# A change to a kernel

A Trainium2 kernel in raw Bass. Each change is traced through the code before it is run; then its result is given, and at the end why.

## The inputs

From the reference program:

~~~python
kernel_name = 'mk_adj_resnorm_d4_adj_r2_9ef2d0'
~~~

The reference program's inputs, by name, type and shape:

~~~text
x: float32 [5120, 64]
adj: float32 [5120, 5120]
L0_gnn_W_u: float32 [64, 64]
L0_gnn_diag_u: float32 [2048]
L0_gnn_par_u: float32 [2]
L0_gnn_W_i: float32 [64, 64]
L0_gnn_diag_i: float32 [3072]
L0_gnn_par_i: float32 [2]
L0_gnn_ln_gamma: float32 [64]
L0_gnn_ln_beta: float32 [64]
L1_gnn_W: float32 [64, 64]
L1_gnn_b: float32 [64]
L2_gnn_t: float32 [1]
L3_gnn_weight: float32 [64, 64]
L3_gnn_bias: float32 [64]
~~~

## The kernel

This version passes the check below. Parts that the changes do not touch are left out, as marked.

~~~python
from contextlib import ExitStack
import concourse.bass as bass
from concourse import mybir
P = 128
F32 = mybir.dt.float32
F32R = mybir.dt.float32r
BF16 = mybir.dt.bfloat16
I16 = mybir.dt.int16
FP8 = mybir.dt.float8e4
U8 = mybir.dt.uint8
ALU = mybir.AluOpType
ACT = mybir.ActivationFunctionType
AX_X = mybir.AxisListType.X
BANK = 512
LN_EPS = 1e-5
F_CONST, B_CONST, R_CONST = 1.0, 0.1, 0.01
MAX_NEIGH = 100
STEP = 128.0
W_UNIT = 2.0 ** (127 - MAX_NEIGH)
def resnorm_kernel(nc, x, adj, W_u, diag_u, par_u, W_i, diag_i, par_i, gamma, beta, W1, b1, W3, b3, out):
    N, F = x.shape
    K = N // P
    JP = 2
    PW = JP * P
    NP = N // PW
    KU = diag_u.shape[0] // P
    GK = 4
    NG = K // GK
    NS = K // 2
    BACK = 4
    SQRT_SLOT = 8
    P2_SLOT = NS // 2
    NB = 5
    KB = K // NB
    RW = KB * P
    MS = RW // PW
# ... lines 37 to 40 left out
    mask_d = nc.dram_tensor("mask_t", [NP, NB, P, JP * RW], U8, kind="Internal").ap()
    ctx = ExitStack()
    with ctx:
        def sb(name, shape, dt=F32):
            return ctx.enter_context(nc.sbuf_tensor(name, shape, dt))
        def sem(name):
            return ctx.enter_context(nc.semaphore(name))
        xa = sb("xa", [P, K, F])
        xb = sb("xb", [P, K, F])
# ... lines 50 to 52 left out
        mask = nat[:, :, :].rearrange("p k c -> p (k c)").bitcast(FP8).rearrange("p (j r) -> p j r", j=K)
        hT = sb("hT", [P, NB * BANK])
        mstage = [hT[:, m * BANK:(m + 1) * BANK].bitcast(FP8) for m in range(NB)]
        xT = [sb(f"xT{i}", [P, KB // 2, P]) for i in range(2)]
        hg = [sb(f"hg{i}", [P, KB, F]) for i in range(2)]
        junk = sb("junk", [P, KB, F])
# ... lines 59 to 62 left out
        wr = [[sb(f"wr{c}{i}", [P, BANK], F32R) for i in range(2)] for c in range(2)]
        wbits = [[at[0][:, 0, (2 * c + i) * BANK:(2 * c + i) * BANK + BANK // 2].bitcast(I16) for i in range(2)]
                 for c in range(2)]
        W2 = sb("W2", [P, 4, P])
        ident = sb("ident", [P, P])
        center = sb("center", [P, P])
        upto = sb("upto", [P, P], BF16)
        rest = sb("rest", [P, P], BF16)
        rows = sb("rows", [P, 4, F])
        par = sb("par", [P, 4])
# ... lines 73 to 75 left out
        dinv = sb("dinv", [P, K])
        sm = sb("sm", [P, 7, K])
        hacc = ctx.enter_context(nc.psum_tensor("hacc", [P, NB * BANK], F32))
        tacc = ctx.enter_context(nc.psum_tensor("tacc", [P, BANK], F32))
        turn = [ctx.enter_context(nc.psum_tensor(f"turn{i}", [P, BANK], F32)) for i in range(2)]
        in_small = sem("in_small")
        made_zero = sem("made_zero")
        consts = sem("consts")
# ... lines 84 to 97 left out
        cen_ready = sem("cen_ready")
        sq_ready = sem("sq_ready")
# ... lines 100 to 102 left out
        chain = sem("chain")
        hT_ready = [sem(f"hT_ready{s}") for s in range(2)]
        h_back = [sem(f"h_back{s}") for s in range(2)]
        h_read = [sem(f"h_read{s}") for s in range(2)]
        x_ready = [sem(f"x_ready{s}") for s in range(3)]
        xt_done = [sem(f"xt_done{s}") for s in range(3)]
        xT_ready = [sem(f"xT_ready{s}") for s in range(3)]
        xw_done = [sem(f"xw_done{s}") for s in range(3)]
        v_ready = [sem(f"v_ready{s}") for s in range(3)]
        dg_done = sem("dg_done")
        cnt_done = sem("cnt_done")
        bits_ready = [sem(f"bits_ready{c}") for c in range(2)]
        w_ready = [sem(f"w_ready{c}") for c in range(2)]
        w_used = sem("w_used")
        oT_ready = [sem(f"oT_ready{c}") for c in range(2)]
        o_back = sem("o_back")
        y_ready = sem("y_ready")
        passed = {nc.sync: sem("passed_sp"), nc.tensor: sem("passed_pe")}
        NVARS0, NVARS1 = 1 + 2 * NB, NP + NB
        cnt = [hacc[:, b * BANK:(b + 1) * BANK] for b in (4, 3)]
        acc = [hacc[:, b * BANK:(b + 1) * BANK] for b in (2, 1)]
        FINISH, FSTEPS, FROOT = 4, 8, 5
        def order(s):
            return list(range(NB)) if s == 0 else list(range(NB - 1, -1, -1))
        block = ctx.enter_context(nc.Block())
        def wait_alone(eng, semaphore, value):
            eng.wait_ge(semaphore, value)
            eng.sem_inc(passed[eng], 1)
        @block.sync
        def _(sp):
            sp.dma_start(xa[:, :, :], x_d).then_inc(in_small, 16)
            sp.dma_start(dg[0:KU, :], diag_u.rearrange("(k p) -> k p", p=P)).then_inc(in_small, 16)
            sp.dma_start(dg[KU:K, :], diag_i.rearrange("(k p) -> k p", p=P)).then_inc(in_small, 16)
            for i, v in enumerate((par_u, par_i)):
                sp.dma_start(par[:, 2 * i:2 * i + 2], v.rearrange("(a n) -> a n", a=1).broadcast_to([P, 2])).then_inc(in_small, 16)
            for i, v in enumerate((gamma, beta, b1, b3)):
                sp.dma_start(rows[:, i, :], v.rearrange("(a n) -> a n", a=1).broadcast_to([P, F])).then_inc(in_small, 16)
            sp.wait_ge(made_zero, 1)
            for i, w in enumerate((W_u, W_i, W1, W3)):
                for h in range(2):
                    sp.dma_start(W2[h * F:(h + 1) * F, i, h * F:(h + 1) * F], w).then_inc(in_small, 16)
            def load(column, grp):
                sp.dma_start(nat[:, GK * grp:GK * (grp + 1), :],
                             adj_d[:, GK * grp:GK * (grp + 1), bass.ds(column, PW)]).then_inc(nat_in[grp], 16)
            def store_mask(p, m):
                sp.dma_start(mask_d[bass.ds(p, 1), m, :, :].rearrange("a p c -> p (a c)"),
                             mstage[m].bitcast(U8)).then_inc(mask_out[m], 16)
            def load_group(s, p, grp, column):
                sp.wait_ge(nat_used[s], p * NG + grp + 1)
                load(column, grp)
# ... lines 153 to 168 left out
            def load_mask(r, q):
                lo = NP - 4 * (q + 1)
                sp.dma_start(mask.bitcast(U8)[:, 2 * lo:2 * lo + 8, :].rearrange("p (n j) r -> p n (j r)", j=JP),
                             mask_d[lo:lo + 4, bass.ds(r, 1), :, :].rearrange("n a p c -> p (n a) c")).then_inc(mask_in[q], 16)
# ... lines 173 to 186 left out
        def _(pool):
# ... lines 188 to 193 left out
            pool.affine_select(out=ident[:, :], in_=ident[:, :], compare_op=ALU.not_equal, fill=1.0,
                               base=0, pattern=[[-1, P]], channel_multiplier=1).then_inc(consts, 1)
            pool.affine_select(out=upto[:, :], in_=upto[:, :], compare_op=ALU.is_ge, fill=0.0,
                               base=0, pattern=[[-1, P]], channel_multiplier=1).then_inc(consts, 1)
            pool.affine_select(out=rest[:, :], in_=rest[:, :], compare_op=ALU.is_ge, fill=0.0,
                               base=0, pattern=[[1, P]], channel_multiplier=-1).then_inc(consts, 1)
            pool.wait_ge(consts, 7)
            pool.memset(center[0:F, F:P], 0.0).then_inc(consts, 1)
            pool.memset(center[F:P, 0:F], 0.0).then_inc(consts, 1)
            pool.wait_ge(consts, 9)
            pool.affine_select(out=center[:, :], in_=center[:, :], compare_op=ALU.not_equal, fill=1.0 - 1.0 / F,
                               base=0, pattern=[[-1, P]], channel_multiplier=1).then_inc(consts, 1)
            pool.affine_select(out=upto[:, :], in_=upto[:, :], compare_op=ALU.not_equal, fill=STEP * MAX_NEIGH,
                               base=0, pattern=[[-1, P]], channel_multiplier=1).then_inc(consts, 1)
            pool.affine_select(out=rest[:, :], in_=rest[:, :], compare_op=ALU.not_equal,
                               fill=-STEP * (MAX_NEIGH + 1),
                               base=0, pattern=[[-1, P]], channel_multiplier=1).then_inc(consts, 1)
            pool.wait_ge(x_ready[0], NB)
            pool.tensor_scalar(xb[:, :, :], xa[:, :, :], 2.0, None, ALU.mult).then_inc(u_ready, 1)
            pool.wait_ge(u_ready, 1)
            pool.tensor_tensor(xb[:, :, :], xb[:, :, :],
                               rows[:, 1, :].rearrange("p (a f) -> p a f", a=1).broadcast_to([P, K, F]),
                               ALU.add).then_inc(u_ready, 1)
            pool.wait_ge(xt_done[2], NB)
            pool.tensor_tensor(xb[:, :, :], xb[:, :, :],
                               rows[:, 3, :].rearrange("p (a f) -> p a f", a=1).broadcast_to([P, K, F]),
                               ALU.add).then_inc(xb3_ready, 1)
        @block.tensor
        def _(pe):
            mm = nc.tensor.matmul
            def turned(dst, src):
                return mm(dst, src, ident[0:src.shape[0], 0:src.shape[0]], start=True, stop=True, is_transpose=True)
            def project(n, i, b, src, weight):
                pe.wait_ge(x_ready[n], NB if n == 0 else i + 1)
                for q in range(KB // 2):
                    k = b * KB + 2 * q
                    last = turned(hacc[:, b * BANK + q * P:b * BANK + (q + 1) * P], src[:, k:k + 2, :].rearrange("p k f -> p (k f)"))
                last.then_inc(xt_done[n], 1)
                pe.wait_ge(xT_ready[n], i + 1)
                for q in range(KB // 2):
                    last = mm(hacc[:, b * BANK + q * P:b * BANK + (q + 1) * P], xT[i % 2][:, q, :],
                              W2[:, weight, :], start=True, stop=True)
                last.then_inc(xw_done[n], 1)
            def first_product(s, p, k):
                h = k % 2
                return mm(tacc[h * F:(h + 1) * F, 0:PW], ez[:, k, :], nat[:, k, :],
                          start=(k < 2), stop=(k >= K - 2), skip_group_check=True)
            def second_product(s, which, n, first, last_panel=False):
                c, j = n // JP, n % JP
                for h in range(2):
                    last = mm(hacc[h * F:(h + 1) * F, c * BANK:(c + 1) * BANK], tv[which][:, j, :],
                              at[which][:, j, (2 * c + h) * BANK:(2 * c + h + 1) * BANK],
                              start=(first and j == 0), stop=(last_panel and j == JP - 1), skip_group_check=True)
                return last
            def buf(s, par_):
                return par_ if s == 0 else 1 - par_
            def back(s, p, par_):
                pe.wait_ge(tT_ready[s], p)
                for j in range(JP):
                    last = turned(turn[(par_ + BACK) % 2][:, j * P:(j + 1) * P], tT[:, j * P:(j + 1) * P])
                last.then_inc(back_done[s], 1)
            def slot(s, p, par_, q, first, transposes, second_first):
                idx = q + (q >= BACK)
                if q == BACK and not first:
                    if transposes:
                        pe.wait_ge(at_ready[s], p * NS + BACK - 2 + 1)
                    back(s, p, par_)
                if q % 2 == 0:
                    pe.wait_ge(nat_in[q // 2], 16 * (p + 1) if s == 0 else 16 * (p + NP))
                if transposes:
                    if idx == BACK + 2 and not first:
                        pe.wait_ge(back_read[s], p)
                    elif idx == BACK + 2:
                        pe.wait_ge(at_ready[s], BACK - 2 + 1)
                    elif not (first and q < 2):
                        prev = p * NS + (q - 2 if q < BACK or q > BACK + 1 else q - 1)
                        pe.wait_ge(at_ready[s], prev + 1)
                    bank = turn[(par_ + idx) % 2]
                    for kk in range(2):
                        for j in range(JP):
                            last = turned(bank[:, j * PW + kk * P:j * PW + (kk + 1) * P],
                                          nat[:, 2 * q + kk, j * P:(j + 1) * P])
                    last.then_inc(tr_done[s], 1)
                if first and q % (KB // 2) == 0:
                    pe.wait_ge(v_ready[s], q // (KB // 2) + 1)
                if q == 0 and not first:
                    pe.wait_ge(tT_ready[s], p)
                for kk in range(2):
                    last = first_product(s, p, 2 * q + kk)
                if q % 2 == 1:
                    last.then_inc(nat_used[s], 1)
                if q == P2_SLOT and not first:
                    pe.wait_ge(tv_ready[s], p)
                if q >= P2_SLOT and not first:
                    second_product(s, (buf(s, par_) + 1) % 2, q - P2_SLOT, second_first)
            def panel(s, p, par_, transposes=True, second_first=False):
                for q in range(NS):
                    slot(s, p, par_, q, False, transposes, second_first)
            def panels(s):
                panel(s, 1, 1, s == 0, True)
                if s == 1:
                    pe.sem_inc(tr_done[s], 2 * NS)
                with pe.Fori(1, NP // 2) as h:
                    panel(s, 2 * h, 0)
                    panel(s, 2 * h + 1, 1)
                pe.wait_ge(at_ready[s], NP * NS)
                back(s, NP, 0)
                pe.wait_ge(tv_ready[s], NP)
                banks = order(s)
                for i, c in enumerate(banks):
                    for j in range(JP):
                        last = second_product(s, buf(s, 1), c * JP + j, False, True)
                    last.then_inc(bank_done[s], 1)
                    if i in (1, 2):
                        turn_group(s, i - 1)
            def turn_group(s, i):
                c = order(s)[i]
                pe.wait_ge(hT_ready[s], i + 1)
                if i >= 2:
                    pe.wait_ge(h_read[s], i - 1)
                for q in range(4):
                    src = hT[:, c * BANK + q * P:c * BANK + (q + 1) * P]
                    dst = turn[i % 2][:, q * P:(q + 1) * P]
                    last = mm(dst, src, center[:, :], start=True, stop=True) if s == 0 else turned(dst, src)
                last.then_inc(h_back[s], 1)
            pe.wait_ge(in_small, 16 * 17)
            pe.wait_ge(consts, 12)
            turned(tacc[:, 0:K], dg[:, :]).then_inc(dg_done, 1)
            for b in range(NB):
                project(0, b, b, xa, 0 if b * KB < KU else 1)
            for q in range(NS):
                slot(0, 0, 0, q, True, True, False)
            panels(0)
# ... lines 327 to 339 left out
                project(2, i, order(1)[i], xb, 3)
            def weigh(r, n):
                for c in range(2):
                    pe.wait_ge(w_ready[c], r * K + n + 1)
                    last = mm(acc[c], s2[:, K - 1 - n, :], wr[c][n % 2][:, :], start=(n == 0), stop=(n == K - 1),
                              skip_group_check=True)
                last.then_inc(w_used, 1)
            def turn_out(r):
                for c in range(2):
                    pe.wait_ge(oT_ready[c], r + 1)
                    for q in range(4):
                        last = turned(turn[c][:, q * P:(q + 1) * P], hT[:, c * BANK + q * P:c * BANK + (q + 1) * P])
                    last.then_inc(o_back, 1)
            def row_group(r, first):
                for n in range(K):
                    j = K - 1 - n
                    if n % 8 == 0:
                        wait_alone(pe, mask_in[n // 8], r * 16 + 16)
                    for c in range(2):
                        mm(cnt[c], upto[:, :], mask[:, j, c * BANK:(c + 1) * BANK], start=(n == 0),
                           stop=False, skip_group_check=True).then_inc(cnt_done, 1)
                    if n == 1 and not first:
                        turn_out(r - 1)
                    if n == 1 and first:
                        pe.wait_ge(v_ready[2], NB)
                    if n > 0:
                        weigh(r, n - 1)
                    for c in range(2):
                        wait_alone(pe, bits_ready[c], r * K + n + 1)
                        if n < K - 1:
                            mm(cnt[c], rest[:, :], mask[:, j, c * BANK:(c + 1) * BANK], start=False,
                               stop=False, skip_group_check=True)
                weigh(r, K - 1)
            pe.wait_ge(v_ready[2], 2)
            row_group(0, True)
            with pe.Fori(1, NB) as r:
# ... lines 376 to 378 left out
        def _(act):
            copy = ACT.Copy
            def root(i, at_, n):
                act.wait_ge(var_ready, i + 1)
                nc.scalar.activation(sm[:, 3, at_:at_ + n], sm[:, 2, at_:at_ + n], ACT.Sqrt).then_inc(sd_ready, 1)
            def squares(i, semaphore, value, src, at_):
                act.wait_ge(semaphore, value)
                if i:
                    act.wait_ge(sq_ready, i)
                for k in range(KB):
                    last = nc.scalar.activation(junk[:, k, :], src[:, k, :], ACT.Square,
                                                accum_out=sm[:, 1, at_ + k:at_ + k + 1])
                last.then_inc(sq_ready, 1)
            def project(n, i, b):
                act.wait_ge(xt_done[n], i + 1)
                nc.scalar.activation(xT[i % 2][:, :, :].rearrange("p q i -> p (q i)"),
                                     hacc[:, b * BANK:(b + 1) * BANK], copy).then_inc(xT_ready[n], 1)
            def panel(s, p, par_, first, reused):
                for q in range(NS):
                    idx = q + (q >= BACK)
                    if q == 0 and reused and s == 0:
                        act.wait_ge(mask_made, (p - 1) * NB)
                    act.wait_ge(tr_done[s], p * NS + q + 1)
                    nc.scalar.activation(at[par_ if s == 0 else 1 - par_][:, :, q * PW:(q + 1) * PW],
                                         turn[(par_ + idx) % 2][:, :].rearrange("p (j c) -> p j c", j=JP),
                                         copy).then_inc(at_ready[s], 1)
                    if q == SQRT_SLOT and s == 1 and not first:
                        root(NVARS0 + p - 1, 0, JP)
            def bank_out(s, i):
                c = order(s)[i]
                act.wait_ge(bank_done[s], i + 1)
                nc.scalar.activation(hT[:, c * BANK:(c + 1) * BANK], hacc[:, c * BANK:(c + 1) * BANK],
                                     copy).then_inc(hT_ready[s], 1)
            for b in range(NB):
                project(0, b, b)
# ... lines 414 to 419 left out
            for m in range(NB):
                act.wait_ge(mask_out[m], 16 * NP)
            bank_out(0, 0)
            bank_out(0, 1)
            for t in range(NB + 2):
                if t >= 2:
                    project(1, t - 2, t - 2)
                if 1 <= t <= NB:
                    squares(2 * t - 1, cen_ready, t, hg[(t - 1) % 2], (t - 1) * KB)
                if t < NB:
                    squares(2 * t, h_read[0], t + 1, hg[t % 2], t * KB)
                if 1 <= t <= NB:
                    root(1 + 2 * t - 1, (t - 1) * KB, KB)
                if t < NB:
                    root(1 + 2 * t, t * KB, KB)
                if t + 2 < NB:
                    bank_out(0, t + 2)
            act.wait_ge(mask_made, NP * NB)
            act.sem_inc(at_ready[1], 2 * NS)
            root(NVARS0, 0, JP)
# ... lines 440 to 443 left out
            bank_out(1, 0)
            bank_out(1, 1)
            for t in range(NB + 1):
                if t >= 1:
                    project(2, t - 1, order(1)[t - 1])
                if t < NB:
                    squares(2 * NB + t, cen_ready, NB + t + 1, hg[t % 2], order(1)[t] * KB)
                    root(NVARS0 + NP + t, order(1)[t] * KB, KB)
                if t + 2 < NB:
                    bank_out(1, t + 2)
            def row_group(r, first):
                for n in range(K):
                    act.wait_ge(cnt_done, (r * K + n) * 2 + 1)
                    nc.scalar.activation(wbits[0][n % 2], cnt[0], ACT.Relu).then_inc(bits_ready[0], 1)
                    act.wait_ge(bits_ready[0], r * K + n + 1)
                    nc.scalar.activation(wr[0][n % 2][:, :], wbits[0][n % 2].bitcast(BF16), copy).then_inc(w_ready[0], 1)
                    for c in range(2):
                        if n == FINISH + 16 * c + 2 * FROOT and not first:
                            root(NVARS0 + NVARS1 + 2 * (r - 1) + c, c * KB // 2, KB // 2)
                act.wait_ge(w_used, r * K + K)
                nc.scalar.activation(hT[:, 0:BANK], acc[0], copy).then_inc(oT_ready[0], 1)
            row_group(0, True)
            with act.Fori(1, NB) as r:
# ... lines 467 to 470 left out
        def _(dve):
            V = nc.vector
            done = [0]
            def link(ins):
                done[0] = done[0] + 1
                ins.then_inc(chain, 1)
                dve.wait_ge(chain, done[0])
            def over_f(col, n):
                return col.rearrange("p (n a) -> p n a", a=1).broadcast_to([P, n, F])
            def over_n(row, n):
                return row.rearrange("p (a f) -> p a f", a=1).broadcast_to([P, n, F])
            def inverse_root(i, at_, n):
                v, sd, r0, u = (sm[:, c, at_:at_ + n] for c in (2, 3, 4, 5))
                dve.wait_ge(sd_ready, i + 1)
                link(V.reciprocal(r0, sd))
                link(V.tensor_tensor(u, r0, r0, ALU.mult))
                link(V.tensor_tensor(u, u, v, ALU.mult))
                link(V.tensor_scalar(u, u, -0.5, 1.5, ALU.mult, ALU.add))
                link(V.tensor_tensor(u, u, r0, ALU.mult))
                return u
            def less_mean(src, at_, n):
                mean = sm[:, 0, at_:at_ + n]
                link(V.tensor_reduce(mean, src, AX_X, ALU.add))
                link(V.tensor_scalar(mean, mean, 1.0 / F, None, ALU.mult))
                return V.tensor_tensor(src, src, over_f(mean, n), ALU.subtract)
            def variance(at_, n):
                V.tensor_scalar(sm[:, 2, at_:at_ + n], sm[:, 1, at_:at_ + n], 1.0 / F, LN_EPS,
                                ALU.mult, ALU.add).then_inc(var_ready, 1)
            dve.wait_ge(in_small, 16 * 17)
            link(V.tensor_tensor(sm[:, 6, 0:1], par[:, 0:1], par[:, 1:2], ALU.mult))
            link(V.tensor_tensor(sm[:, 6, 1:2], par[:, 2:3], par[:, 3:4], ALU.mult))
            dve.wait_ge(dg_done, 1)
            link(V.tensor_scalar(g[:, 0:KU], tacc[:, 0:KU], sm[:, 6, 0:1], None, ALU.mult))
            V.tensor_scalar(g[:, KU:K], tacc[:, KU:K], sm[:, 6, 1:2], None, ALU.mult).then_inc(x_ready[0], NB)
            dve.wait_ge(x_ready[0], NB)
            def group(t, b):
                return t[:, b * KB:(b + 1) * KB, :]
            def bank(b):
                return hacc[:, b * BANK:(b + 1) * BANK].rearrange("p (n f) -> p n f", n=KB)
            for b in range(NB):
                dve.wait_ge(xw_done[0], b + 1)
                if b >= 2:
                    dve.wait_ge(v_ready[0], b - 1)
                link(V.tensor_tensor(hg[b % 2][:, :, :], bank(b), over_f(g[:, b * KB:(b + 1) * KB], KB), ALU.mult))
                V.tensor_tensor(group(ez, b), hg[b % 2][:, :, :], group(xa, b), ALU.add).then_inc(v_ready[0], 1)
            def take(s, p):
                dve.wait_ge(nat_used[s], (p + 1) * NG)
                return V.tensor_copy(tT[:, :], tacc[:, 0:PW]).then_inc(tT_ready[s], 1)
            def halves(par_):
                return turn[(par_ + BACK) % 2][:, 0:PW].rearrange("p (j h f) -> p j f h", j=JP, h=2)
            def masks(p, par_, m, first):
                rows_ = slice(m * RW, (m + 1) * RW)
                dve.wait_ge(at_ready[0], p * NS + MS * (m + 1))
                if not first:
                    dve.wait_ge(mask_out[m], p * 16)
                V.tensor_reduce(degp[:, bass.ds(p * JP, JP), m], at[par_][:, :, rows_], AX_X, ALU.add)
                V.tensor_scalar(mstage[m].rearrange("p (j r) -> p j r", j=JP), at[par_][:, :, rows_], 0.0, None,
                                ALU.not_equal, saturate=False).then_inc(mask_made, 1)
            def panel0(p, par_, first):
                if not first:
                    dve.wait_ge(back_done[0], p)
                    V.tensor_reduce(tv[1 - par_][:, :, :], halves(par_), AX_X, ALU.add).then_inc(tv_ready[0], 1)
                for m in range(NB - 1):
                    masks(p, par_, m, first)
                take(0, p)
                masks(p, par_, NB - 1, first)
# ... lines 537 to 541 left out
            dve.wait_ge(back_done[0], NP)
            V.tensor_reduce(tv[1][:, :, :], halves(0), AX_X, ALU.add).then_inc(tv_ready[0], 1)
            dve.wait_ge(mask_made, NP * NB)
            link(V.tensor_reduce(sm[:, 0, :], degp[:, :, :], AX_X, ALU.add))
            link(V.tensor_scalar(sm[:, 0, :], sm[:, 0, :], 1.0, None, ALU.add))
            link(V.tensor_scalar(sm[:, 1, :], sm[:, 0, :], 0.0, None, ALU.is_gt))
            V.tensor_scalar(sm[:, 2, :], sm[:, 0, :], 2.0 ** -100, None, ALU.max).then_inc(var_ready, 1)
            u = inverse_root(0, 0, K)
            link(V.tensor_tensor(dinv[:, :], u, sm[:, 1, :], ALU.mult))
            def turned_group(s, i):
                dve.wait_ge(h_back[s], i + 1)
                return turn[i % 2][:, :].rearrange("p (q h f) -> p h q f", q=4, h=2)
            def by_half(t):
                return t.rearrange("p (h q) f -> p h q f", h=2)
            def first_norm_ends(b):
                w = hg[b % 2][:, :, :]
                u = inverse_root(1 + 2 * b, b * KB, KB)
                link(V.tensor_tensor(w, w, over_f(u, KB), ALU.mult))
                link(V.tensor_tensor(w, w, over_n(rows[:, 0, :], KB), ALU.mult))
                link(V.tensor_tensor(w, w, group(xb, b), ALU.add))
                less_mean(w, b * KB, KB).then_inc(cen_ready, 1)
            def first_norm_starts(b):
                src = turned_group(0, b)
                if b >= 2:
                    dve.wait_ge(x_ready[1], b - 1)
                V.tensor_copy(by_half(hg[b % 2][:, :, :]), src).then_inc(h_read[0], 1)
            def make_z(b):
                dve.wait_ge(xw_done[1], b + 1)
                V.tensor_tensor(group(ez, b), bank(b), over_f(dinv[:, b * KB:(b + 1) * KB], KB),
                                ALU.mult).then_inc(v_ready[1], 1)
            dve.wait_ge(u_ready, 2)
            for t in range(NB + 2):
                if 1 <= t <= NB:
                    first_norm_ends(t - 1)
                if t < NB:
                    first_norm_starts(t)
                if t >= 2:
                    make_z(t - 2)
                if 1 <= t <= NB:
                    dve.wait_ge(sq_ready, 2 * t)
                    variance((t - 1) * KB, KB)
                if t < NB:
                    dve.wait_ge(sq_ready, 2 * t + 1)
                    variance(t * KB, KB)
                if 1 <= t <= NB:
                    b = t - 1
                    u = inverse_root(2 + 2 * b, b * KB, KB)
                    V.tensor_tensor(group(xb, b), hg[b % 2][:, :, :], over_f(u, KB), ALU.mult).then_inc(x_ready[1], 1)
            def x2_of(p, par_, column_block):
                y, sq = cy, cc
                dve.wait_ge(back_done[1], p)
                blk = bass.ds(column_block, JP)
                V.tensor_reduce(y, halves(par_), AX_X, ALU.add).then_inc(back_read[1], 1)
                dve.wait_ge(back_read[1], p)
                link(V.tensor_tensor(y, y, ez[:, blk, :], ALU.add))
                link(V.tensor_tensor(y, y, over_f(dinv[:, blk], JP), ALU.mult))
                link(V.tensor_tensor(y, y, over_n(rows[:, 2, :], JP), ALU.add))
                link(V.scalar_tensor_tensor(y, y, 0.0, xb[:, blk, :], ALU.max, ALU.add))
                link(less_mean(y, 0, JP))
                link(V.tensor_tensor(sq, y, y, ALU.mult))
                link(V.tensor_reduce(sm[:, 1, 0:JP], sq, AX_X, ALU.add))
                variance(0, JP)
                u = inverse_root(NVARS0 + p - 1, 0, JP)
                dst = tv[par_][:, :, :]
                V.tensor_tensor(dst, y, over_f(u, JP), ALU.mult).then_inc(tv_ready[1], 1)
                dve.wait_ge(tv_ready[1], p)
                V.tensor_copy(xa[:, blk, :], dst)
                link(V.tensor_scalar(sq, dst, -B_CONST, F_CONST, ALU.mult, ALU.add))
                link(V.tensor_tensor(xb[:, blk, :], sq, dst, ALU.add))
            X2_LINKS = 4 + 3 + 2 + 5 + 2
            take(1, 0)
            x2_of(1, 1, (NP - 1) * JP)
            take(1, 1)
# ... lines 615 to 627 left out
            def x3_starts(i):
# ... lines 629 to 631 left out
                src = turned_group(1, i)
                if i >= 2:
                    dve.wait_ge(x_ready[2], i - 1)
                V.tensor_tensor(by_half(w), src, by_half(group(xa, b)), ALU.mult).then_inc(h_read[1], 1)
                dve.wait_ge(h_read[1], i + 1)
                link(V.tensor_reduce(outer, w, AX_X, ALU.add))
                link(V.tensor_scalar(outer, outer, R_CONST, None, ALU.mult))
                link(V.tensor_tensor(w, group(xb, b), over_f(outer, KB), ALU.subtract))
                less_mean(w, b * KB, KB).then_inc(cen_ready, 1)
            def x3_ends(i):
                b = order(1)[i]
                u = inverse_root(NVARS0 + NP + i, b * KB, KB)
                V.tensor_tensor(group(xb, b), hg[i % 2][:, :, :], over_f(u, KB), ALU.mult).then_inc(x_ready[2], 1)
            def make_s(i):
                b = order(1)[i]
                dve.wait_ge(xw_done[2], i + 1)
                high, low = group(s2, b)[:, :, 0:F], group(s2, b)[:, :, F:2 * F]
                link(V.tensor_scalar(high, bank(b), W_UNIT, None, ALU.mult))
                V.scalar_tensor_tensor(low, bank(b), W_UNIT, high.bitcast(F32), ALU.mult, ALU.subtract).then_inc(v_ready[2], 1)
            for t in range(NB + 1):
                if t >= 1:
# ... lines 653 to 657 left out
                if t < NB:
                    dve.wait_ge(sq_ready, 2 * NB + t + 1)
                    variance(order(1)[t] * KB, KB)
            HK = KB // 2
            def finish(r, c, i):
# ... lines 663 to 682 left out
                elif i == 7:
                    V.tensor_tensor(xa[:, blk, :], o, over_f(sm[:, 5, c * HK:(c + 1) * HK], HK),
                                    ALU.mult).then_inc(y_ready, 1)
                    dve.wait_ge(y_ready, r * 2 + c + 1)
            FINISH_LINKS = 2 * (1 + 1 + 2 + 1 + 1 + 1 + 5)
            def row_group(r, first):
                for n in range(K):
                    dve.wait_ge(cnt_done, (r * K + n) * 2 + 2)
                    V.tensor_scalar(wbits[1][n % 2], cnt[1], 0.0, None, ALU.max).then_inc(bits_ready[1], 1)
                    dve.wait_ge(bits_ready[1], r * K + n + 1)
                    V.tensor_copy(wr[1][n % 2][:, :], wbits[1][n % 2].bitcast(BF16)).then_inc(w_ready[1], 1)
                    for c in range(2):
                        i, odd = divmod(n - FINISH - 16 * c, 2)
                        if not first and not odd and 0 <= i < FSTEPS:
                            finish(r - 1, c, i)
                dve.wait_ge(w_used, r * K + K)
                V.tensor_copy(hT[:, BANK:2 * BANK], acc[1]).then_inc(oT_ready[1], 1)
            row_group(0, True)
            dve.wait_ge(xb3_ready, 1)
# ... lines 702 to 709 left out
_INS = ['x', 'adj', 'L0_gnn_W_u', 'L0_gnn_diag_u', 'L0_gnn_par_u', 'L0_gnn_W_i', 'L0_gnn_diag_i', 'L0_gnn_par_i',
        'L0_gnn_ln_gamma', 'L0_gnn_ln_beta', 'L1_gnn_W', 'L1_gnn_b', 'L3_gnn_weight', 'L3_gnn_bias']
def kernel(**inputs):
# ... lines 713 to 718 left out
    for name in _INS:
        a = _np.ascontiguousarray(inputs[name])
        arrays[f"in_{name}"] = a
        args.append(nc.dram_tensor(f"in_{name}", a.shape, _mybir.dt.from_np(a.dtype), kind="ExternalInput").ap())
    shape = inputs['x'].shape
    args.append(nc.dram_tensor("out_x", shape, F32, kind="ExternalOutput").ap())
# ... lines 725 to 728 left out
~~~

## The check

Each version is built for the chip and then run in the instruction-level simulator with its race detector on. The run must end, and the outputs must be finite and agree with the reference within bounds. A version can fail by a data race, a semaphore race, a deadlock, NaN or inf, wrong values, a read of memory that it has not written, or a refusal by the build. The simulator fills memory that was never written with NaN and refuses most reads of bytes that still belong to an earlier tile.

## Change 1, to the kernel above

~~~diff
--- before.py
+++ after.py
@@ -66,6 +66,7 @@
         W2 = sb("W2", [P, 4, P])
         ident = sb("ident", [P, P])
         center = sb("center", [P, P])
+        centerg = sb("centerg", [P, P])
         upto = sb("upto", [P, P], BF16)
         rest = sb("rest", [P, P], BF16)
         rows = sb("rows", [P, 4, F])
@@ -103,7 +104,9 @@
         chain = sem("chain")
         hT_ready = [sem(f"hT_ready{s}") for s in range(2)]
         h_back = [sem(f"h_back{s}") for s in range(2)]
-        h_read = [sem(f"h_read{s}") for s in range(2)]
+        h_read = sem("h_read")
+        hg_back = sem("hg_back")
+        centerg_ready = sem("centerg_ready")
         x_ready = [sem(f"x_ready{s}") for s in range(3)]
         xt_done = [sem(f"xt_done{s}") for s in range(3)]
         xT_ready = [sem(f"xT_ready{s}") for s in range(3)]
@@ -111,14 +114,14 @@
         v_ready = [sem(f"v_ready{s}") for s in range(3)]
         dg_done = sem("dg_done")
         cnt_done = sem("cnt_done")
-        bits_ready = [sem(f"bits_ready{c}") for c in range(2)]
-        w_ready = [sem(f"w_ready{c}") for c in range(2)]
+        bits_ready = sem("bits_ready")
+        w_ready = sem("w_ready")
         w_used = sem("w_used")
         oT_ready = [sem(f"oT_ready{c}") for c in range(2)]
         o_back = sem("o_back")
         y_ready = sem("y_ready")
         passed = {nc.sync: sem("passed_sp"), nc.tensor: sem("passed_pe")}
-        NVARS0, NVARS1 = 1 + 2 * NB, NP + NB
+        NVARS0, NVARS1 = 1 + NB + 1, NP + NB
         cnt = [hacc[:, b * BANK:(b + 1) * BANK] for b in (4, 3)]
         acc = [hacc[:, b * BANK:(b + 1) * BANK] for b in (2, 1)]
         FINISH, FSTEPS, FROOT = 4, 8, 5
@@ -224,11 +227,15 @@
             def turned(dst, src):
                 return mm(dst, src, ident[0:src.shape[0], 0:src.shape[0]], start=True, stop=True, is_transpose=True)
             def project(n, i, b, src, weight):
+                turn_x(n, i, b, src)
+                project_x(n, i, b, weight)
+            def turn_x(n, i, b, src):
                 pe.wait_ge(x_ready[n], NB if n == 0 else i + 1)
                 for q in range(KB // 2):
                     k = b * KB + 2 * q
                     last = turned(hacc[:, b * BANK + q * P:b * BANK + (q + 1) * P], src[:, k:k + 2, :].rearrange("p k f -> p (k f)"))
                 last.then_inc(xt_done[n], 1)
+            def project_x(n, i, b, weight):
                 pe.wait_ge(xT_ready[n], i + 1)
                 for q in range(KB // 2):
                     last = mm(hacc[:, b * BANK + q * P:b * BANK + (q + 1) * P], xT[i % 2][:, q, :],
@@ -310,17 +317,26 @@
                 c = order(s)[i]
                 pe.wait_ge(hT_ready[s], i + 1)
                 if i >= 2:
-                    pe.wait_ge(h_read[s], i - 1)
+                    pe.wait_ge(*((sq_ready, 2 * (i - 2) + 1) if s == 0 else (h_read, i - 1)))
                 for q in range(4):
                     src = hT[:, c * BANK + q * P:c * BANK + (q + 1) * P]
                     dst = turn[i % 2][:, q * P:(q + 1) * P]
                     last = mm(dst, src, center[:, :], start=True, stop=True) if s == 0 else turned(dst, src)
                 last.then_inc(h_back[s], 1)
+                if s == 0:
+                    for q in range(4):
+                        last = mm(hacc[:, c * BANK + q * P:c * BANK + (q + 1) * P],
+                                  hT[:, c * BANK + q * P:c * BANK + (q + 1) * P], centerg[:, :], start=True, stop=True)
+                    last.then_inc(hg_back, 1)
             pe.wait_ge(in_small, 16 * 17)
             pe.wait_ge(consts, 12)
             turned(tacc[:, 0:K], dg[:, :]).then_inc(dg_done, 1)
+            turn_x(0, 0, 0, xa)
             for b in range(NB):
-                project(0, b, b, xa, 0 if b * KB < KU else 1)
+                if b + 1 < NB:
+                    turn_x(0, b + 1, b + 1, xa)
+                project_x(0, b, b, 0 if b * KB < KU else 1)
+            pe.wait_ge(centerg_ready, 1)
             for q in range(NS):
                 slot(0, 0, 0, q, True, True, False)
             panels(0)
@@ -340,7 +356,7 @@
                 project(2, i, order(1)[i], xb, 3)
             def weigh(r, n):
                 for c in range(2):
-                    pe.wait_ge(w_ready[c], r * K + n + 1)
+                    pe.wait_ge(w_ready, (r * K + n) * 2 + c + 1)
                     last = mm(acc[c], s2[:, K - 1 - n, :], wr[c][n % 2][:, :], start=(n == 0), stop=(n == K - 1),
                               skip_group_check=True)
                 last.then_inc(w_used, 1)
@@ -356,19 +372,19 @@
                     if n % 8 == 0:
                         wait_alone(pe, mask_in[n // 8], r * 16 + 16)
                     for c in range(2):
-                        mm(cnt[c], upto[:, :], mask[:, j, c * BANK:(c + 1) * BANK], start=(n == 0),
-                           stop=False, skip_group_check=True).then_inc(cnt_done, 1)
+                        cols = slice(c * BANK, (c + 1) * BANK)
+                        if n > 0:
+                            wait_alone(pe, bits_ready, (r * K + n - 1) * 2 + c + 1)
+                            mm(cnt[c], rest[:, :], mask[:, j + 1, cols], start=False, stop=False,
+                               skip_group_check=True)
+                        mm(cnt[c], upto[:, :], mask[:, j, cols], start=(n == 0), stop=False,
+                           skip_group_check=True).then_inc(cnt_done, 1)
                     if n == 1 and not first:
                         turn_out(r - 1)
                     if n == 1 and first:
                         pe.wait_ge(v_ready[2], NB)
                     if n > 0:
                         weigh(r, n - 1)
-                    for c in range(2):
-                        wait_alone(pe, bits_ready[c], r * K + n + 1)
-                        if n < K - 1:
-                            mm(cnt[c], rest[:, :], mask[:, j, c * BANK:(c + 1) * BANK], start=False,
-                               stop=False, skip_group_check=True)
                 weigh(r, K - 1)
             pe.wait_ge(v_ready[2], 2)
             row_group(0, True)
@@ -386,11 +402,14 @@
                 if i:
                     act.wait_ge(sq_ready, i)
                 for k in range(KB):
-                    last = nc.scalar.activation(junk[:, k, :], src[:, k, :], ACT.Square,
+                    last = nc.scalar.activation(junk[:, k, :],
+                                                src[:, k, :] if len(src.shape) == 3 else src[:, k // 4, k % 4, :], ACT.Square,
                                                 accum_out=sm[:, 1, at_ + k:at_ + k + 1])
                 last.then_inc(sq_ready, 1)
             def project(n, i, b):
                 act.wait_ge(xt_done[n], i + 1)
+                if n == 0 and i >= 2:
+                    act.wait_ge(xw_done[0], i - 1)
                 nc.scalar.activation(xT[i % 2][:, :, :].rearrange("p q i -> p (q i)"),
                                      hacc[:, b * BANK:(b + 1) * BANK], copy).then_inc(xT_ready[n], 1)
             def panel(s, p, par_, first, reused):
@@ -422,18 +441,17 @@
             bank_out(0, 0)
             bank_out(0, 1)
             for t in range(NB + 2):
+                if t + 2 < NB:
+                    bank_out(0, t + 2)
+                if t < NB:
+                    squares(2 * t, h_back[0], t + 1,
+                            turn[t % 2][:, :].rearrange("p (q h f) -> p h q f", q=4, h=2), t * KB)
                 if t >= 2:
                     project(1, t - 2, t - 2)
                 if 1 <= t <= NB:
                     squares(2 * t - 1, cen_ready, t, hg[(t - 1) % 2], (t - 1) * KB)
-                if t < NB:
-                    squares(2 * t, h_read[0], t + 1, hg[t % 2], t * KB)
-                if 1 <= t <= NB:
-                    root(1 + 2 * t - 1, (t - 1) * KB, KB)
-                if t < NB:
-                    root(1 + 2 * t, t * KB, KB)
-                if t + 2 < NB:
-                    bank_out(0, t + 2)
+                if t <= NB:
+                    root(1 + t, max(t - 1, 0) * KB, (1 if t in (0, NB) else 2) * KB)
             act.wait_ge(mask_made, NP * NB)
             act.sem_inc(at_ready[1], 2 * NS)
             root(NVARS0, 0, JP)
@@ -444,19 +462,18 @@
             bank_out(1, 0)
             bank_out(1, 1)
             for t in range(NB + 1):
+                if t + 2 < NB:
+                    bank_out(1, t + 2)
                 if t >= 1:
                     project(2, t - 1, order(1)[t - 1])
                 if t < NB:
                     squares(2 * NB + t, cen_ready, NB + t + 1, hg[t % 2], order(1)[t] * KB)
                     root(NVARS0 + NP + t, order(1)[t] * KB, KB)
-                if t + 2 < NB:
-                    bank_out(1, t + 2)
             def row_group(r, first):
                 for n in range(K):
-                    act.wait_ge(cnt_done, (r * K + n) * 2 + 1)
-                    nc.scalar.activation(wbits[0][n % 2], cnt[0], ACT.Relu).then_inc(bits_ready[0], 1)
-                    act.wait_ge(bits_ready[0], r * K + n + 1)
-                    nc.scalar.activation(wr[0][n % 2][:, :], wbits[0][n % 2].bitcast(BF16), copy).then_inc(w_ready[0], 1)
+                    for c in range(2):
+                        act.wait_ge(cnt_done, (r * K + n) * 2 + c + 1)
+                        nc.scalar.activation(wbits[c][n % 2], cnt[c], ACT.Relu).then_inc(bits_ready, 1)
                     for c in range(2):
                         if n == FINISH + 16 * c + 2 * FROOT and not first:
                             root(NVARS0 + NVARS1 + 2 * (r - 1) + c, c * KB // 2, KB // 2)
@@ -483,10 +500,9 @@
                 v, sd, r0, u = (sm[:, c, at_:at_ + n] for c in (2, 3, 4, 5))
                 dve.wait_ge(sd_ready, i + 1)
                 link(V.reciprocal(r0, sd))
-                link(V.tensor_tensor(u, r0, r0, ALU.mult))
+                link(V.scalar_tensor_tensor(u, r0, -0.5, r0, ALU.mult, ALU.mult))
                 link(V.tensor_tensor(u, u, v, ALU.mult))
-                link(V.tensor_scalar(u, u, -0.5, 1.5, ALU.mult, ALU.add))
-                link(V.tensor_tensor(u, u, r0, ALU.mult))
+                link(V.scalar_tensor_tensor(u, u, 1.5, r0, ALU.add, ALU.mult))
                 return u
             def less_mean(src, at_, n):
                 mean = sm[:, 0, at_:at_ + n]
@@ -497,6 +513,9 @@
                 V.tensor_scalar(sm[:, 2, at_:at_ + n], sm[:, 1, at_:at_ + n], 1.0 / F, LN_EPS,
                                 ALU.mult, ALU.add).then_inc(var_ready, 1)
             dve.wait_ge(in_small, 16 * 17)
+            dve.wait_ge(consts, 12)
+            V.tensor_tensor(centerg[:, :].rearrange("p (n f) -> p n f", n=2), center[:, :].rearrange("p (n f) -> p n f", n=2),
+                            over_n(rows[:, 0, :], 2), ALU.mult).then_inc(centerg_ready, 1)
             link(V.tensor_tensor(sm[:, 6, 0:1], par[:, 0:1], par[:, 1:2], ALU.mult))
             link(V.tensor_tensor(sm[:, 6, 1:2], par[:, 2:3], par[:, 3:4], ALU.mult))
             dve.wait_ge(dg_done, 1)
@@ -544,10 +563,10 @@
             dve.wait_ge(mask_made, NP * NB)
             link(V.tensor_reduce(sm[:, 0, :], degp[:, :, :], AX_X, ALU.add))
             link(V.tensor_scalar(sm[:, 0, :], sm[:, 0, :], 1.0, None, ALU.add))
-            link(V.tensor_scalar(sm[:, 1, :], sm[:, 0, :], 0.0, None, ALU.is_gt))
+            link(V.tensor_scalar(dinv[:, :], sm[:, 0, :], 0.0, None, ALU.is_gt))
             V.tensor_scalar(sm[:, 2, :], sm[:, 0, :], 2.0 ** -100, None, ALU.max).then_inc(var_ready, 1)
             u = inverse_root(0, 0, K)
-            link(V.tensor_tensor(dinv[:, :], u, sm[:, 1, :], ALU.mult))
+            link(V.tensor_tensor(dinv[:, :], u, dinv[:, :], ALU.mult))
             def turned_group(s, i):
                 dve.wait_ge(h_back[s], i + 1)
                 return turn[i % 2][:, :].rearrange("p (q h f) -> p h q f", q=4, h=2)
@@ -555,38 +574,35 @@
                 return t.rearrange("p (h q) f -> p h q f", h=2)
             def first_norm_ends(b):
                 w = hg[b % 2][:, :, :]
-                u = inverse_root(1 + 2 * b, b * KB, KB)
-                link(V.tensor_tensor(w, w, over_f(u, KB), ALU.mult))
-                link(V.tensor_tensor(w, w, over_n(rows[:, 0, :], KB), ALU.mult))
+                u = sm[:, 5, b * KB:(b + 1) * KB]
+                dve.wait_ge(hg_back, b + 1)
+                if b >= 2:
+                    dve.wait_ge(x_ready[1], b - 1)
+                for h in range(2):
+                    src = bank(b).rearrange("p (q h) f -> p h q f", h=2)[:, h, :, :]
+                    ins = V.tensor_tensor(w[:, 4 * h:4 * h + 4, :], src, over_f(u[:, 4 * h:4 * h + 4], 4), ALU.mult)
+                link(ins)
                 link(V.tensor_tensor(w, w, group(xb, b), ALU.add))
                 less_mean(w, b * KB, KB).then_inc(cen_ready, 1)
-            def first_norm_starts(b):
-                src = turned_group(0, b)
-                if b >= 2:
-                    dve.wait_ge(x_ready[1], b - 1)
-                V.tensor_copy(by_half(hg[b % 2][:, :, :]), src).then_inc(h_read[0], 1)
             def make_z(b):
                 dve.wait_ge(xw_done[1], b + 1)
                 V.tensor_tensor(group(ez, b), bank(b), over_f(dinv[:, b * KB:(b + 1) * KB], KB),
                                 ALU.mult).then_inc(v_ready[1], 1)
             dve.wait_ge(u_ready, 2)
             for t in range(NB + 2):
+                lo, n = max(t - 1, 0) * KB, (1 if t in (0, NB) else 2) * KB
                 if 1 <= t <= NB:
                     first_norm_ends(t - 1)
-                if t < NB:
-                    first_norm_starts(t)
                 if t >= 2:
                     make_z(t - 2)
-                if 1 <= t <= NB:
-                    dve.wait_ge(sq_ready, 2 * t)
-                    variance((t - 1) * KB, KB)
-                if t < NB:
-                    dve.wait_ge(sq_ready, 2 * t + 1)
-                    variance(t * KB, KB)
+                if t <= NB:
+                    dve.wait_ge(sq_ready, min(2 * t + 1, 2 * NB))
+                    variance(lo, n)
+                    inverse_root(1 + t, lo, n)
                 if 1 <= t <= NB:
                     b = t - 1
-                    u = inverse_root(2 + 2 * b, b * KB, KB)
-                    V.tensor_tensor(group(xb, b), hg[b % 2][:, :, :], over_f(u, KB), ALU.mult).then_inc(x_ready[1], 1)
+                    V.tensor_tensor(group(xb, b), hg[b % 2][:, :, :], over_f(sm[:, 5, b * KB:(b + 1) * KB], KB),
+                                    ALU.mult).then_inc(x_ready[1], 1)
             def x2_of(p, par_, column_block):
                 y, sq = cy, cc
                 dve.wait_ge(back_done[1], p)
@@ -608,7 +624,7 @@
                 V.tensor_copy(xa[:, blk, :], dst)
                 link(V.tensor_scalar(sq, dst, -B_CONST, F_CONST, ALU.mult, ALU.add))
                 link(V.tensor_tensor(xb[:, blk, :], sq, dst, ALU.add))
-            X2_LINKS = 4 + 3 + 2 + 5 + 2
+            X2_LINKS = 4 + 3 + 2 + 4 + 2
             take(1, 0)
             x2_of(1, 1, (NP - 1) * JP)
             take(1, 1)
@@ -632,8 +648,8 @@
                 src = turned_group(1, i)
                 if i >= 2:
                     dve.wait_ge(x_ready[2], i - 1)
-                V.tensor_tensor(by_half(w), src, by_half(group(xa, b)), ALU.mult).then_inc(h_read[1], 1)
-                dve.wait_ge(h_read[1], i + 1)
+                V.tensor_tensor(by_half(w), src, by_half(group(xa, b)), ALU.mult).then_inc(h_read, 1)
+                dve.wait_ge(h_read, i + 1)
                 link(V.tensor_reduce(outer, w, AX_X, ALU.add))
                 link(V.tensor_scalar(outer, outer, R_CONST, None, ALU.mult))
                 link(V.tensor_tensor(w, group(xb, b), over_f(outer, KB), ALU.subtract))
@@ -684,13 +700,12 @@
                     V.tensor_tensor(xa[:, blk, :], o, over_f(sm[:, 5, c * HK:(c + 1) * HK], HK),
                                     ALU.mult).then_inc(y_ready, 1)
                     dve.wait_ge(y_ready, r * 2 + c + 1)
-            FINISH_LINKS = 2 * (1 + 1 + 2 + 1 + 1 + 1 + 5)
+            FINISH_LINKS = 2 * (1 + 1 + 2 + 1 + 1 + 1 + 4)
             def row_group(r, first):
                 for n in range(K):
-                    dve.wait_ge(cnt_done, (r * K + n) * 2 + 2)
-                    V.tensor_scalar(wbits[1][n % 2], cnt[1], 0.0, None, ALU.max).then_inc(bits_ready[1], 1)
-                    dve.wait_ge(bits_ready[1], r * K + n + 1)
-                    V.tensor_copy(wr[1][n % 2][:, :], wbits[1][n % 2].bitcast(BF16)).then_inc(w_ready[1], 1)
+                    for c in range(2):
+                        dve.wait_ge(bits_ready, (r * K + n) * 2 + c + 1)
+                        V.tensor_copy(wr[c][n % 2][:, :], wbits[c][n % 2].bitcast(BF16)).then_inc(w_ready, 1)
                     for c in range(2):
                         i, odd = divmod(n - FINISH - 16 * c, 2)
                         if not first and not odd and 0 <= i < FSTEPS:
~~~

### Trace

**Step 1. The hunks, in order.**
- `centerg`: a new SBUF tensor, [128, 128] fp32, 512 bytes per partition.
- Semaphores: `h_read` becomes a single one; `hg_back` and `centerg_ready` are new; `bits_ready` and `w_ready` each go from two to one. The net is one fewer. `NVARS0` goes from 11 to 7.
- PE `project` splits into `turn_x` and `project_x`. `turn_group` waits on `sq_ready` for s = 0 and adds four matmuls into `hacc` bank c. The opening projection loop is software-pipelined and a `centerg_ready` wait is added.
- PE `weigh` and `row_group`: new counts, and the `rest` matmul moves to the next trip.
- ACT `squares` accepts a 4-D source. `project` gains a wait. The first-norm loop is reordered and reads `turn`. The second loop moves `bank_out`. `row_group` clips both c.
- DVE: `inverse_root` is shorter, `centerg` is built, the degree flag moves to `dinv`, the first-norm loop is rewritten, and link counts and `row_group` change.

Sizes: `hacc` bank = 512 = KB·F and `center` is built in two halves of F, so F = 64, KB = 8, K = 40, NP = 20.

**Step 2. Is `centerg` written before it is read?** DVE waits `in_small` 16·17 (the `rows` loads) and the new `consts` 12 (the last pool selects), then writes all 128 columns with `.then_inc(centerg_ready, 1)`. PE runs `pe.wait_ge(centerg_ready, 1)` before the first panel, and `turn_group` comes much later. The inputs are two SBUF tensors starting at partition 0, legal for VectorE. This closes.

**Step 3. The pipelined opening projection.** PE issues turn_x(0), turn_x(1), project_x(0), turn_x(2), project_x(1), and so on. ACT project i = 0 and 1 fill `xT[0]` and `xT[1]`. Could i = 2 overwrite `xT[0]` while project_x(0) reads it? The added `act.wait_ge(xw_done[0], i - 1)` asks for 1, which project_x(0) gives. PE reaches project_x(0) after turn_x(1), which needs only `x_ready[0]`. For i = 4 the wait is 3, given by project_x(2). Neither a race nor a cycle appears.

**Step 4. `turn_group(0, i)` and its new bank write.** The added matmuls write `hacc` bank c after `pe.wait_ge(hT_ready[s], i + 1)`, so ACT's copy out of that bank has finished. DVE reads the bank only after `dve.wait_ge(hg_back, b + 1)`. Each output is 128 columns inside one bank with `start=True`, and nothing accumulates there. The order holds.

**Step 5. The reordered first-norm loop on ACT.** The loop now runs `bank_out`, then `squares(2 * t, h_back[0], ...)`, then `project`, then `squares(2 * t - 1, cen_ready, ...)`, then `root`. Previously the odd index came before the even one.

`squares` still holds, as unchanged lines:
`if i:` / `act.wait_ge(sq_ready, i)`,
and it ends in `last.then_inc(sq_ready, 1)`. Does the count reach i in the new order?

- t = 0: `bank_out(0, 2)` waits `bank_done[0]` 3. PE gives that after turn_group(0, 0), which needs `hT_ready[0]` 1 from the earlier `bank_out(0, 0)`. `squares(0)` waits `h_back[0]` 1 and has no `sq_ready` wait; it brings `sq_ready` to 1. `root(1, 0, 8)` waits `var_ready` 2: DVE's degree line gives 1, and its t = 0 trip waits `sq_ready` min(1, 10) = 1 and then runs `variance`, giving 2. ACT passes on.
- t = 1: `bank_out(0, 3)` waits `bank_done[0]` 4, which PE gives after turn_group(0, 1), whose `hT_ready[0]` 2 is there. Next is `squares(2, h_back[0], 2, ...)`. `h_back[0]` reaches 2, then ACT runs `act.wait_ge(sq_ready, 2)`. The count is 1.

**Step 6. Can anything else raise `sq_ready` to 2?** The only printed increment is in `squares`, on ACT. The next call is `squares(1, cen_ready, 1, ...)`, which stands after the blocked wait in the same ACT instruction stream. The Trainium skill describes ScalarE's queue as strict FIFO and gives each engine one instruction stream, so squares(1) cannot pass the wait.

Could left-out ACT lines before the loop have added one? In the passing code DVE's t = 0 `dve.wait_ge(sq_ready, 1)` must mean that squares(0) has finished, and the second loop's `squares(2 * NB + t, ...)` starts at wait 10 after exactly ten calls. The numbering leaves no spare increment.

The other engines then stop as well. DVE at t = 1 finishes first_norm_ends(0), raises `cen_ready` to 1 and waits `sq_ready` 3. PE can pass turn_group(0, 2), which waits `sq_ready` 1, but turn_group(0, 3) asks for 3. The hang does not depend on timing.

**Step 7. `row_group`.** At n > 0, `rest` uses `mask[:, j + 1, cols]`, the tile of trip n − 1, after `bits_ready` ≥ (40r + n − 1)·2 + c + 1. ACT raises that in the order c = 0, 1. For n = 1, r = 0, c = 0 the value is 1; for n = 39, c = 1 it is 78. Could ACT overwrite `wbits[c][n % 2]` at trip n + 2 too early? Its `cnt_done` follows `weigh(r, n)` on PE, which waits `w_ready` for both casts. The refill of `mask` sits in left-out SP lines.

**Step 8. Remaining places.** `inverse_root` now has four links: (−0.5·r0)·r0, times v, then (u + 1.5)·r0, the same formula; `X2_LINKS` and `FINISH_LINKS` drop by one per root to match. Roots use indices 0 and 1 to 6, so `NVARS0` = 7 agrees. The flag in `dinv` avoids `sm[:, 1]`, which ACT's `squares` now writes earlier. In the second loop `bank_out(1, 2)` waits `bank_done[1]` 3, whose only precondition is `hT_ready[1]` 1, already given. `finish`, `kernel` and `x3_starts` are partly left out.

**Step 9. Weighing.** One fault is certain on every schedule: at t = 1 ACT waits for `sq_ready` 2 with the count at 1, and its own later instruction holds the missing increment. The parts that run earlier (steps 2 to 4) show no race or bad read. The forecast is a deadlock in the first-norm loop.

Verdict before the run: it deadlocks (chance of passing: 4 in 100).

### Result

The version deadlocked.

~~~text
DeadlockException: Deadlock detected!
simulate(): machine quiescent with 55 timeline(s) still parked — deadlock:
  core 0 I-1333: parked on SemWait { wait: SyncWait { sync_type: semaphore, id: 155, ant_name: Some("x_ready1"), wait_mode: sem_ge_imm, wait_value: Some(1), wait_reg: None }, receive_overhead_ns: 29 }
  core 0 I-219: parked on SemWait { wait: SyncWait { sync_type: semaphore, id: 125, ant_name: Some("nat_used1"), wait_mode: sem_ge_imm, wait_value: Some(1), wait_reg: None }, receive_overhead_ns: 0 }
  core 0 I-3714: parked on SemWait { wait: SyncWait { sync_type: semaphore, id: 141, ant_name: Some("sq_ready"), wait_mode: sem_ge_imm, wait_value: Some(2), wait_reg: None }, receive_overhead_ns: 8 }
[cut]
~~~

## Trying a fix

Step 5 found this fault: I-3714, parked on `sq_ready` 2, is ACT's even `squares` at t = 1. The parked `x_ready1` 1 and `nat_used1` 1 follow from it. Indices must count calls: max(2t − 1, 0) for even groups, min(2t, 2·NB − 1) for odd. The message is cut.

~~~diff
--- before.py
+++ after.py
@@ -445,10 +445,10 @@
                     bank_out(0, t + 2)
                 if t < NB:
-                    squares(2 * t, h_back[0], t + 1,
+                    squares(max(2 * t - 1, 0), h_back[0], t + 1,
                             turn[t % 2][:, :].rearrange("p (q h f) -> p h q f", q=4, h=2), t * KB)
                 if t >= 2:
                     project(1, t - 2, t - 2)
                 if 1 <= t <= NB:
-                    squares(2 * t - 1, cen_ready, t, hg[(t - 1) % 2], (t - 1) * KB)
+                    squares(min(2 * t, 2 * NB - 1), cen_ready, t, hg[(t - 1) % 2], (t - 1) * KB)
                 if t <= NB:
                     root(1 + t, max(t - 1, 0) * KB, (1 if t in (0, NB) else 2) * KB)
~~~

The ten calls now wait for 0, 1, 2 up to 9 earlier ones, so each write of `junk` and each increment stays ordered, and the second loop still starts at 10. DVE's 1, 3, 5, 7, 9, 10 and PE's 1, 3, 5 then follow. The left-out PE lines may order `turn_group` and `project` in a way that blocks the new ACT order, and the left-out mask refill may clash with the later `rest` reads. Both look less likely than a pass. Chance of passing: 82 in 100.

The patched version passed the check.

The pass confirms that the new indices cure the fault: the parked wait is met and the ScalarE reorder is kept. The patch adds no order beyond the former chain. `turn_group(0, 3)` and `turn_group(0, 4)` still ask `sq_ready` for 3 and 5, where 2 and 4 now cover the reads of `turn`. Each waits for one `squares` call more than those reads need, which is safe. The patched version was not run on a chip.

## Why change 1 failed

The rule comes from the code: `squares` waits for a count equal to its own index, `if i:` / `act.wait_ge(sq_ready, i)`, and raises that count by one, so calls must be issued in index order. The former loop issued index 2t − 1 before 2t, so the count always fitted.

A chip would hang too: each engine has one instruction stream, and the Trainium skill calls ScalarE's queue strict FIFO. A chip was not run.

The trace in hindsight. No fault turned up outside steps 5 and 6. Step 5 decided it by hand-running t = 1; step 6 closed the escape through the in-order ScalarE stream.

Step 6 ruled out a spare increment from unprinted ACT lines by the numbering alone; the parked wait agrees that they did not supply the needed one. Step 6's remark on `turn_group(0, 3)` depends on left-out PE lines. In the printed code `x_ready[1]` is awaited for 1 by PE's `turn_x` of the second projection and by DVE's `first_norm_ends(2)`, and the latter stands behind DVE's own wait for `sq_ready` 3. The parked `x_ready1` 1 therefore suggests that PE stopped at that `turn_x`, before it reached `turn_group(0, 3)`. The hang is the same either way.

The pass of the patched version bears out steps 2 to 4, 7 and 8 for the simulator only. The trace named no second fault.

To carry over. When calls that wait on a count equal to their own index are reordered within one engine's stream, list the indices in the new issue order and compare each with the number of increments that can arrive before it. Where only these calls raise the count, an index above the number of calls already issued blocks for good. A smaller index does not block, but it orders the call after fewer of the earlier ones, so check that those still cover what it needs.
